# A change to a kernel

A Trainium2 kernel in raw Bass. Each change is traced through the code before it is run; then its result is given, and at the end why.

## The reference

~~~python
import numpy as np
import jax
import jax.numpy as jnp
def _softmax(x, axis=-1):
    return jax.nn.softmax(x, axis=axis)
def _gelu(x):
    return jax.nn.gelu(x, approximate=True)
def _silu(x):
    return jax.nn.silu(x)
def _sigmoid(x):
    return jax.nn.sigmoid(x)
def _layernorm(x, axis=-1, eps=1e-05):
    m = jnp.mean(x, axis=axis, keepdims=True)
    v = jnp.var(x, axis=axis, keepdims=True)
    return (x - m) / jnp.sqrt(v + eps)
def _scatter_add(tgt, idx, src, axis=0):
    return tgt.at[idx].add(src)
def _segment_sum(src, seg, n):
    return jax.ops.segment_sum(src, seg, n)
kernel_name = 'mk_adj_ffn_d1_adj_r2_43191f'
def setup_inputs(seed: int=0):
    np.random.seed(seed)
    _w = jnp.asarray
    def _rec_inputs():
        import jax
        import jax.numpy as jnp
        _gk = jax.random.key(seed)
        x = 7.22e-05 + 1 * jax.random.normal(jax.random.fold_in(_gk, 1), (2048, 256), jnp.float32)
        _a = jax.random.bernoulli(jax.random.fold_in(_gk, 2), 0.000976562, (2048, 2048))
        _a = jnp.logical_or(_a, jnp.eye(2048, dtype=bool))
        _af = _a.astype(jnp.float32)
        _af = _af * jax.random.uniform(jax.random.fold_in(_gk, 3), (2048, 2048), jnp.float32, 0.05, 1)
        adj = _af
        return (x, adj)
    x, adj = _rec_inputs()
    def _L0_gnn_setup():
        import jax, jax.numpy as jnp
        import numpy as np
        N = 8192
        F_IN = 256
        F_OUT = 256
        key = jax.random.key(seed)
        k = jax.random.split(key, 6)
        h = jax.random.normal(k[0], (N, F_IN), dtype=jnp.float32)
        adj = jax.random.uniform(k[1], (N, N), dtype=jnp.float32)
        W_neigh = jax.random.normal(k[2], (F_OUT, F_IN), dtype=jnp.float32) * (1.0 / np.sqrt(F_IN))
        b_neigh = jax.random.normal(k[3], (F_OUT,), dtype=jnp.float32) * 0.01
        W_self = jax.random.normal(k[4], (F_OUT, F_IN), dtype=jnp.float32) * (1.0 / np.sqrt(F_IN))
        b_self = jax.random.normal(k[5], (F_OUT,), dtype=jnp.float32) * 0.01
        return {'h': h, 'adj': adj, 'W_neigh': W_neigh, 'b_neigh': b_neigh, 'W_self': W_self, 'b_self': b_self}
    _L0_gnn_all = _L0_gnn_setup()
    _L0_gnn_in = {k: v for k, v in _L0_gnn_all.items() if k in ('W_neigh', 'b_neigh', 'W_self', 'b_self')}
    del _L0_gnn_all
    def _L0_ffn_setup():
        import jax, jax.numpy as jnp
        import numpy as np
        D_MODEL = 256
        N_EXPERTS = 8
        D_FF = 1024
        TOP_K = 2
        B, S = (2, 1024)
        key = jax.random.key(seed)
        ks = jax.random.split(key, 4)
        init = lambda k, shape, fan_in: jax.random.normal(k, shape, jnp.float32) / np.float32(np.sqrt(fan_in))
        return {'x': jax.random.normal(ks[0], (B, S, D_MODEL), jnp.float32), 'Wg': init(ks[1], (D_MODEL, N_EXPERTS), D_MODEL), 'bg': jnp.zeros((N_EXPERTS,), jnp.float32), 'W1': init(ks[2], (N_EXPERTS, D_MODEL, D_FF), D_MODEL), 'b1': jnp.zeros((N_EXPERTS, D_FF), jnp.float32), 'W2': init(ks[3], (N_EXPERTS, D_FF, D_MODEL), D_FF), 'b2': jnp.zeros((N_EXPERTS, D_MODEL), jnp.float32)}
    _L0_ffn_all = _L0_ffn_setup()
    _L0_ffn_in = {k: v for k, v in _L0_ffn_all.items() if k in ('Wg', 'bg', 'W1', 'b1', 'W2', 'b2')}
    del _L0_ffn_all
    return {'x': x, 'adj': adj, 'L0_gnn_W_neigh': _L0_gnn_in['W_neigh'], 'L0_gnn_b_neigh': _L0_gnn_in['b_neigh'], 'L0_gnn_W_self': _L0_gnn_in['W_self'], 'L0_gnn_b_self': _L0_gnn_in['b_self'], 'L0_ffn_Wg': _L0_ffn_in['Wg'], 'L0_ffn_bg': _L0_ffn_in['bg'], 'L0_ffn_W1': _L0_ffn_in['W1'], 'L0_ffn_b1': _L0_ffn_in['b1'], 'L0_ffn_W2': _L0_ffn_in['W2'], 'L0_ffn_b2': _L0_ffn_in['b2']}
def reference(x, adj, L0_gnn_W_neigh, L0_gnn_b_neigh, L0_gnn_W_self, L0_gnn_b_self, L0_ffn_Wg, L0_ffn_bg, L0_ffn_W1, L0_ffn_b1, L0_ffn_W2, L0_ffn_b2):
    import jax
    import jax.numpy as jnp
    def _L0_gnn_ref(h, adj, W_neigh, b_neigh, W_self, b_self):
        import jax, jax.numpy as jnp
        import numpy as np
        N = 8192
        F_IN = 256
        F_OUT = 256
        deg = jnp.sum(adj, axis=1, keepdims=True) + 1e-05
        adj_norm = adj / deg
        h_neigh = adj_norm @ h
        out = h_neigh @ W_neigh.T + b_neigh + h @ W_self.T + b_self
        return jax.nn.relu(out)
    def _L0_ffn_ref(x, Wg, bg, W1, b1, W2, b2):
        import jax, jax.numpy as jnp
        import numpy as np
        D_MODEL = 256
        N_EXPERTS = 8
        D_FF = 1024
        TOP_K = 2
        B, S = (2, 1024)
        b, s, d = x.shape
        xt = x.reshape(-1, d)
        logits = xt @ Wg + bg
        probs = jax.nn.softmax(logits, axis=-1)
        top_p, top_i = jax.lax.top_k(probs, TOP_K)
        top_p = top_p / top_p.sum(axis=-1, keepdims=True)
        T = xt.shape[0]
        combine = jnp.zeros((T, N_EXPERTS), x.dtype).at[jnp.arange(T)[:, None], top_i].add(top_p)
        h = jax.nn.relu(jnp.einsum('td,edf->etf', xt, W1) + b1[:, None, :])
        y = jnp.einsum('etf,efd->etd', h, W2) + b2[:, None, :]
        out = jnp.einsum('te,etd->td', combine, y)
        return out.reshape(b, s, d)
    x = x + _L0_gnn_ref(_layernorm(x, axis=-1), adj, L0_gnn_W_neigh, L0_gnn_b_neigh, L0_gnn_W_self, L0_gnn_b_self)
    x = x + _L0_ffn_ref(_layernorm(x, axis=-1)[None], L0_ffn_Wg, L0_ffn_bg, L0_ffn_W1, L0_ffn_b1, L0_ffn_W2, L0_ffn_b2)[0]
    return x
_drawn_inputs = setup_inputs
def setup_inputs(seed=0):
    import zlib
    import numpy as np
    out = dict(_drawn_inputs(seed))
    spreads = {'L0_ffn_bg': (0.0, 0.1), 'L0_ffn_b1': (0.0, 0.1), 'L0_ffn_b2': (0.0, 0.1)}
    factors = {'L0_gnn_b_neigh': 3.613, 'L0_gnn_b_self': 3.109}
    for name, (base, spread) in spreads.items():
        noise = np.random.default_rng([zlib.crc32(name.encode()), seed]).standard_normal(out[name].shape)
        drawn = base * np.exp(spread * noise) if base else spread * noise
        out[name] = jnp.asarray(drawn.astype(out[name].dtype))
    for name, factor in factors.items():
        out[name] = (out[name] * factor).astype(out[name].dtype)
    return out
~~~

## The kernel

This version passes the check below. Parts that the changes do not touch are left out, as marked.

~~~python
from contextlib import ExitStack
import concourse.bass as bass
from concourse import mybir
F32 = mybir.dt.float32
F32R = mybir.dt.float32r
BF16 = mybir.dt.bfloat16
I32 = mybir.dt.int32
U32 = mybir.dt.uint32
ALU = mybir.AluOpType
ACT = mybir.ActivationFunctionType
AX = mybir.AxisListType
Rows = bass.IndirectOffsetOnAxis
P = 128
EPS = 1e-5
TOPK = 2
SLOT = 2 * P
NOWHERE = float(1 << 20)
def gnn_moe_kernel(nc, x, adj_t, wn_t, ws_t, b_neigh, b_self, wg, bg, w12, b1_t, b2, out):
    N, D = x.shape
    E, F = b1_t.shape[0], b1_t.shape[1] * b1_t.shape[2]
    T = N // P
    DC = D // P
    FC = F // P
    G1 = D + 2
# ... lines 25 to 38 stand in the diff
            return ctx.enter_context(nc.sbuf_tensor(name, shape, dt))
        def sem(name):
            return ctx.enter_context(nc.semaphore(name))
        def sems(name, n=2):
            return [sem(f"{name}{j}") for j in range(n)]
        ident = sb("ident", [P, P])
        upper = sb("upper", [P, P], BF16)
# ... lines 46 to 52 stand in the diff
        bias_s = sb("bias_s", [P, D])
        bias = sb("bias", [P, D])
# ... lines 55 to 60 left out
        adj_raw = sb("adj_raw", [P, 2, N])
        split = sb("split", [P, max(4 * WW, T * (G1 + D) + 4 * N)], F32R)
# ... lines 63 to 65 left out
        zr = sb("zr", [P, RING, RW])
# ... lines 67 to 72 left out
        hot_pos = sb("hot_pos", [P, TOPK, E])
# ... lines 74 to 76 left out
        base0 = sb("base0", [P, E])
        eps = sb("eps", [P, 1])
        warm = sb("warm", [P, 2])
        slot_i = sb("slot_i", [P, RING, TOPK], I32)
        thr = sb("thr", [P, 8])
        tri = sb("tri", [P, E, E])
        iota_s = sb("iota_s", [P, NS])
        tb8 = sb("tb8", [P, 2, E, E])
        cnt = sb("cnt", [P, 3, E])
# ... lines 86 to 100 stand in the diff
        kept = sb("kept", [P, 2, 2], I32)
        zg = sb("zg", [P, 2, 2, RW])
        h_raw = sb("h_raw", [P, 2, 2 * SLOT])
        h_hi = sb("h_hi", [P, FC, SLOT], F32R)
        h_lo = sb("h_lo", [P, FC, SLOT], F32R)
        ex = sb("ex", [P, 2])
        num = sb("num", [P, 2])
        den = sb("den", [P, 2])
        coef = sb("coef", [P, 2, 2])
        y_b = sb("y_b", [P, 2 * D])
# ... lines 111 to 113 left out
        def adj_split(b, part):
            at = T * (G1 + D) + (2 * b + part) * N
            return split[:, at:at + N]
        def w_split(b, part):
            return split[:, (2 * b + part) * WW:(2 * b + part + 1) * WW]
# ... lines 119 to 125 stand in the diff
        ones_ready = sem("ones_ready")
        dve_own = sem("dve_own")
# ... lines 128 to 144 left out
        fill_ready = sem("fill_ready")
        first_fill, fill_out = sem("first_fill"), sem("fill_out")
        past_ready = sem("past_ready")
        w_in, b_in, row_in = sems("w_in"), sems("b_in"), sems("row_in")
        w_hi_ready, w_lo_ready = sem("w_hi_ready"), sem("w_lo_ready")
        zt_ps, zt_hi_ready, zt_lo_ready = sem("zt_ps"), sem("zt_hi_ready"), sem("zt_lo_ready")
        hid_ps, hid_relu, hid_hi, hid_lo = sem("hid_ps"), sem("hid_relu"), sem("hid_hi"), sem("hid_lo")
        ex_ready, coef_step = sem("ex_ready"), sem("coef_step")
        y_ps, y_biased, y_ready = sem("y_ps"), sem("y_biased"), sem("y_ready")
        y_added = sems("y_added")
        kept_ready = sem("kept_ready")
        passed = {e: sem(f"passed_{e}") for e in ("sp", "pool", "dve")}
        NQ = FC // 2
        RELUS = [2 + 6 * (q // 2) + 4 * (q % 2) for q in range(NQ)]
        CHOICE = 4
# ... lines 160 to 168 stand in the diff
                x_v = x.rearrange("(t p) d -> p t d", p=P)
                for j in range(4):
                    sp.dma_start(x_sb[:, 4 * j:4 * j + 4, :], x_v[:, 4 * j:4 * j + 4, :]).then_inc(x_in[j], 16)
                sp.dma_start(gw_raw[:, :, 0:D], wn_t.rearrange("(c p) f -> p c f", p=P)).then_inc(gw_in, 16)
                sp.dma_start(gw_raw[:, :, D:2 * D], ws_t.rearrange("(c p) f -> p c f", p=P)).then_inc(gw_in, 16)
                sp.dma_start(bias_n[:], b_neigh[None, :].to_broadcast([P, D])).then_inc(bias_in, 16)
                sp.dma_start(bias_s[:], b_self[None, :].to_broadcast([P, D])).then_inc(bias_in, 16)
                sp.dma_start(wg_sb[:], wg.rearrange("(c p) e -> p c e", p=P)).then_inc(bias_in, 16)
                sp.dma_start(bg_sb[:], bg[None, :].to_broadcast([P, E])).then_inc(bias_in, 16)
                for b in range(2):
                    sp.dma_start(adj_raw[:, b, :], adj_t[b]).then_inc(adj_in[b], 16)
# ... lines 180 to 185 stand in the diff
                def store(i, b):
                    sp.wait_ge(z_ready, i + 1)
                    sp.dma_start(out[bass.ds(i * P, P), :], x1[:, b, :]).then_inc(x1_out[b], 16)
                with sp.Fori(0, T // 2 - 2) as k:
                    for b in range(2):
                        store(2 * k + b, b)
                        sp.wait_ge(adj_lo, 4 * k + 2 * b + 6)
                        sp.dma_start(adj_raw[:, b, :], adj_t[bass.ds(2 * k + b + 4, 1)].rearrange("a p n -> (a p) n")).then_inc(adj_in[b], 16)
                for i in range(T - 4, T):
# ... lines 195 to 249 stand in the diff
            def _(pool):
                pool.memset(ones[:], 1.0).then_inc(ones_ready, 1)
                pool.memset(ident[:], 0.0)
                pool.memset(upper[:], 1.0)
                pool.memset(zr[:], 0.0)
                pool.memset(zeros[:], 0.0)
# ... lines 256 to 262 stand in the diff
                pool.iota(base0[:], [[CAP, E]], base=0, channel_multiplier=0, allow_small_or_imprecise_dtypes=True)
# ... lines 264 to 277 stand in the diff
                    for c in range(TOPK):
                        pool.wait_ge(row_out[r][c], 16 * k)
                    pool.tensor_copy(zr[:, r, TOKEN:TOKEN + 1].bitcast(I32), tokens[:, bass.ds(i, 1)])
                    pool.tensor_copy(zr[:, r, FIRST:FIRST + 1], top_i[:, b, 0:1])
                    pool.tensor_tensor(zr[:, r, DROP:DROP + 1], top[:, b, 1:2], top[:, b, 0:1], ALU.subtract).then_inc(tail_ready, 1)
# ... lines 283 to 285 left out
                    for c in range(TOPK):
                        pool.indirect_dma_start(rows, Rows(slot_i[:, r, c:c + 1], 0), zr[:, r, :],
                                                None).then_inc(row_out[r][c], 16)
                with pool.Fori(0, T // RING) as k:
                    for r in range(RING):
# ... lines 291 to 302 stand in the diff
                    for j in range(2):
# ... lines 304 to 315 stand in the diff
                act.activation(warm[:, 0:1], ones[:, 0:1], ACT.Sqrt)
                act.wait_ge(gw_in, 32)
                act.activation(gw_hi[:], gw_raw[:], ACT.Copy).then_inc(gw_split, 1)
                act.wait_ge(var_all, 1)
                act.activation(ln[:, 1, :], ln[:, 0, :], ACT.Sqrt).then_inc(std_all, 1)
                def rows_high(i, b):
                    act.wait_ge(ht_ps, i + 1)
                    act.activation(zt[:, 2 * D * b:2 * D * b + D], bank[b][:, 0:D], ACT.Copy).then_inc(ht_hi, 1)
                def features_high(i, b):
                    act.wait_ge(gs_ps, i + 1)
                    act.activation(g_hi[:, bass.ds(i, 1), 0:D], bank[2 + b][:, None, 0:D], ACT.Copy).then_inc(g_hi_ready, 1)
                def high(i, b, half, k):
                    act.wait_ge(adj_in[b], 16 * k + 16)
                    cols = slice(half * HALF, half * HALF + HALF)
                    act.activation(adj_split(b, 0)[:, cols], adj_raw[:, b, cols], ACT.Copy).then_inc(adj_hi, 1)
# ... lines 331 to 339 left out
                def root(i):
                    act.wait_ge(var_ready, i + 1)
                    act.activation(sm[:, 4:5], mv[:, 0, 1:2], ACT.Sqrt, bias=eps[:]).then_inc(std_ready, 1)
                def logits_in(i):
                    act.wait_ge(zt_r_ps, i + 1)
                    act.activation(ztf[:], bank[6][:, 0:D], ACT.Copy).then_inc(zt_r_sb, 1)
# ... lines 346 to 354 left out
                with act.Fori(1, T // 2 - 1) as k:
# ... lines 356 to 362 left out
                for i in (T - 2, T - 1):
                    logits_in(i - 1)
# ... lines 365 to 405 stand in the diff
                    if not isinstance(s, int) or s >= 2:
                        act.wait_ge(y_added[0], 16 * s - 16)
                        act.wait_ge(y_added[1], 16 * s - 16)
# ... lines 409 to 426 stand in the diff
                def link(ins):
                    own[0] += 1
                    ins.then_inc(dve_own, 1)
                    dve.wait_ge(dve_own, own[0])
                for j in range(4):
                    dve.wait_ge(x_in[j], 16)
                    for t in range(4 * j, 4 * j + 4):
                        last = dve.bn_stats(stats[:, t, :], x_sb[:, t, :])
# ... lines 435 to 437 left out
                    link(last)
                for t in range(T - 4, T):
                    last = dve.bn_aggr(mv[:, t, :], stats[:, t, :])
                link(last)
                dve.tensor_scalar(ln[:, 0, :], mv[:, :, 1], EPS, None, ALU.add).then_inc(var_all, 1)
# ... lines 443 to 448 left out
                def normed(i, b):
                    dve.tensor_scalar(hn[:, b, None, :], x_sb[:, bass.ds(i, 1), :], mv[:, bass.ds(i, 1), 0], ln[:, 3, bass.ds(i, 1)],
                                      ALU.subtract, ALU.mult).then_inc(hn_ready, 1)
# ... lines 452 to 469 left out
                def low(i, b, half, k):
                    dve.wait_ge(adj_hi, 2 * i + half + 1)
                    cols = slice(half * HALF, half * HALF + HALF)
# ... lines 473 to 522 left out
                def turn(i, r, k4, choose=True, placed=True, lows=True):
# ... lines 524 to 572 left out
                    dve.scalar_tensor_tensor(out=sm[:, 8:9], in0=sm[:, 7:8], scalar=1.5, in1=sm[:, 5:6],
                                             op0=ALU.add, op1=ALU.mult).then_inc(dve_own, 1)
# ... lines 575 to 578 left out
                    dve.tensor_scalar(zr[:, r, 0:D], x1[:, b, :], mv[:, 0, 0:1], sm[:, 8:9], ALU.subtract,
                                      ALU.mult).then_inc(z_ready, 1)
# ... lines 581 to 594 left out
                def tlink(ins):
                    tn[0] += 1
# ... lines 597 to 653 stand in the diff
                        hi = h_hi[:, 2 * q:2 * q + 2, :].rearrange("p a t -> p (a t)")
                        if q % 2 == 0:
                            dve.tensor_copy(hi, raw).then_inc(hid_hi, 1)
# ... lines 657 to 683 stand in the diff
                def rows_t(i, b):
                    pe.wait_ge(hn_ready, i + 1)
                    if not isinstance(i, int) or i >= 2:
                        pe.wait_ge(ht_lo, i - 1)
                    for c in range(DC):
                        last = pe.transpose(bank[b][:, c * P:c * P + P], hn[:, b, c * P:c * P + P], ident[:])
                    last.then_inc(ht_ps, 1)
                def products(out_ap, terms):
                    for n, (o, w, m) in enumerate(terms):
                        last = pe.matmul(o, w, m, start=(n == 0), stop=(n == len(terms) - 1), skip_group_check=True)
                    return last
# ... lines 695 to 717 left out
                def aggregate(b, j0, j1):
                    hi, lo = adj_split(b, 0), adj_split(b, 1)
                    for j in range(j0, j1):
# ... lines 721 to 723 left out
                        last = pe.matmul(bank[b][:, 0:G1], lo[:, jj], g_hi[:, j, :], start=False, stop=(j == T - 1),
                                         skip_group_check=True)
                    return last
                def transpose_z(i, r):
# ... lines 728 to 730 left out
                    for c in range(DC):
                        last = pe.transpose(bank[6][:, c * P:c * P + P], zr[:, r, c * P:c * P + P], ident[:])
                    last.then_inc(zt_r_ps, 1)
                def logits(i):
# ... lines 735 to 737 left out
                    for c in range(DC):
                        last = pe.matmul(bank[7][:, 0:E], ztf[:, c * P:c * P + P], wg_sb[:, c, :], start=(c == 0), stop=(c == DC - 1))
# ... lines 740 to 768 left out
                with pe.Fori(1, T // RING) as k:
# ... lines 770 to 776 left out
                ranks(T - 2, 0)
                ranks(T - 1, 1)
# ... lines 779 to 797 stand in the diff
                        for c in range(2):
                            o = bank[2 + q][:, c * SLOT:c * SLOT + SLOT]
                            terms = []
                            for d in range(DC):
                                f = slice(d * F + (2 * q + c) * P, d * F + (2 * q + c) * P + P)
                                t = slice(d * SLOT, d * SLOT + SLOT)
# ... lines 804 to 832 stand in the diff
    import concourse.bacc as bacc
    from concourse.bass_utils import run_bass_kernel_spmd
    x, adj, w1, b1, w2, b2 = (np.asarray(a) for a in (x, adj, L0_ffn_W1, L0_ffn_b1, L0_ffn_W2, L0_ffn_b2))
# ... lines 836 to 859 left out
~~~

## The check

Each version is built for the chip and then run in the instruction-level simulator with its race detector on. The run must end, and the outputs must be finite and agree with the reference within bounds. A version can fail by a data race, a semaphore race, a deadlock, NaN or inf, wrong values, a read of memory that it has not written, or a refusal by the build. The simulator fills memory that was never written with NaN and refuses most reads of bytes that still belong to an earlier tile. The race detector takes semaphore waits and drains, with what follows from them, as order. Queue order serves between TensorE's matmuls and transposes, except in the row-tile case below; on another engine it does not order a compute instruction's write after an earlier compute instruction's read, whatever the distance. It also counts as data races, when nothing orders them, two engines on one PSUM bank and 32-partition quadrant, reads included; two matmuls from different row tiles of one tiling mode into one bank and quadrant; and two Pool instructions in which different Q7 cores both read or both write the same 16 partitions, the cores being counted from each operand's start partition. A wait on an engine's compute instruction covers its earlier compute instructions. Most reads of SBUF or PSUM bytes last written under another tensor's name are refused, padding included.

## Change 1, to the kernel above

~~~diff
--- before.py
+++ after.py
@@ -25,14 +25,16 @@
     HALF = N // 2
     WW = DC * F + FC * D
     WCH = WW // 4
-    SLOTS = (TOPK * N + E * SLOT - 1) // SLOT
-    TURNS = (SLOTS + 1) // 2
+    MAIN = 2 * SLOT
+    FIXED = E * (MAIN // SLOT)
+    OVER = max(min(e * ((N - MAIN + SLOT - 1) // SLOT), (TOPK * N - e * MAIN + e * (SLOT - 1)) // SLOT) for e in range(1, E + 1))
+    TURNS = (OVER + 1) // 2
     NS = 2 * TURNS + 2
     RING = 4
     RW = D + 4
     TOKEN, DROP, FIRST = D, D + 1, D + 2
     assert T % RING == 0 and T >= 3 * RING and DC == 2 and FC % 2 == 0 and WCH == F
-    CAP = N + SLOT
+    CAP = N + MAIN
     rows = nc.dram_tensor("rows", (E * CAP, RW), F32, kind="Internal").ap()
     with ExitStack() as ctx:
         def sb(name, shape, dt=F32):
@@ -46,7 +48,7 @@
         ones = sb("ones", [P, P], BF16)
         iota_e = sb("iota_e", [P, E])
         tokens = sb("tokens", [P, T], I32)
-        row_no = sb("row_no", [P, 2])
+        row_no = sb("row_no", [P, MAIN // P])
         wg_sb = sb("wg_sb", [P, DC, E])
         bg_sb = sb("bg_sb", [P, E])
         bias_n = sb("bias_n", [P, D])
@@ -86,15 +88,15 @@
         ends = sb("ends", [P, 2, E])
         ge = sb("ge", [P, 3, NS, E])
         tab_f = sb("tab_f", [P, 6, NS])
-        past = sb("past", [P, NS, 2], I32)
+        past = sb("past", [P, FIXED + NS, 2], I32)
         zeros = sb("zeros", [P, RW])
         fill_at = sb("fill_at", [1, E], I32)
-        past_f = sb("past_f", [P, NS, 2])
+        past_f = sb("past_f", [P, FIXED + NS, 2])
         tab = sb("tab", [P, 2, NS], I32)
         turn_slot = sb("turn_slot", [P, TURNS])
         used = sb("used", [P, TURNS])
-        last_f = sb("last_f", [P, 1])
-        last_turn = sb("last_turn", [P, 1], I32)
+        turns_f = sb("turns_f", [P, 1])
+        turns_i = sb("turns_i", [P, 1], I32)
         w_raw = sb("w_raw", [P, 2, WW])
         b1_sb = sb("b1_sb", [P, 2, FC])
         b2_sb = sb("b2_sb", [P, 2, D])
@@ -119,7 +121,8 @@
         gw_raw = y_c[:].rearrange("p b j d -> p (b j d)").rearrange("p (c f) -> p c f", c=DC)
         gw_hi = h_hi[:, 0:FC // 2, :].rearrange("p a t -> p (a t)").rearrange("p (c f) -> p c f", c=DC)
         gw_lo = h_hi[:, FC // 2:FC, :].rearrange("p a t -> p (a t)").rearrange("p (c f) -> p c f", c=DC)
-        bank = [ctx.enter_context(nc.psum_tensor(f"bank{j}", [P, 512], F32)) for j in range(8)]
+        both = ctx.enter_context(nc.psum_tensor("both", [P, 2, 512], F32))
+        bank = [both[:, j, :] for j in range(2)] + [ctx.enter_context(nc.psum_tensor(f"bank{j}", [P, 512], F32)) for j in range(2, 8)]
         x_in = sems("x_in", 4)
         gw_in, bias_in = sem("gw_in"), sem("bias_in")
         consts = sem("consts")
@@ -160,9 +163,9 @@
         LN2 = 8
         def settle(eng, name):
             eng.sem_inc(passed[name], 1)
-        def last_of(eng):
+        def turns_of(eng):
             eng.wait_ge(table_ready, 1)
-            return eng.value_load(last_turn[0:1, 0:1], min_val=0, max_val=TURNS - 1)
+            return eng.value_load(turns_i[0:1, 0:1], min_val=0, max_val=TURNS)
         with nc.Block() as block:
             @block.sync
             def _(sp):
@@ -180,6 +183,9 @@
                 sp.dma_start(w_raw[:, 0, :], w12[0]).then_inc(w_in[0], 16)
                 sp.dma_start(b1_sb[:, 0, :], b1_t[0]).then_inc(b_in[0], 16)
                 sp.dma_start(b2_sb[:, 0, :], b2[0:1, :].to_broadcast([P, D])).then_inc(b_in[0], 16)
+                sp.wait_ge(consts, 1)
+                sp.dma_start(rows[0:MAIN, :].rearrange("(j p) w -> p j w", p=P),
+                             zeros[:, None, :].to_broadcast([P, MAIN // P, RW])).then_inc(first_fill, 16)
                 for b in range(2):
                     sp.wait_ge(adj_lo, 2 * b + 2)
                     sp.dma_start(adj_raw[:, b, :], adj_t[2 + b]).then_inc(adj_in[b], 16)
@@ -195,55 +201,66 @@
                     store(i, i % 2)
                 def load_rows(b, at):
                     sp.dma_start(zg[:, b, :, :], rows[bass.ds(at, SLOT), :].rearrange("(j p) w -> p j w", p=P)).then_inc(row_in[b], 16)
-                def first_row(s):
-                    return sp.value_load(tab[0:1, 1, bass.ds(s, 1)], min_val=0, max_val=E * CAP - SLOT)
-                def fill_after(e, done):
-                    at = sp.value_load(fill_at[0:1, e:e + 1], min_val=0, max_val=E * CAP - SLOT)
-                    sp.dma_start(rows[bass.ds(at, SLOT), :].rearrange("(j p) w -> p j w", p=P),
-                                 zeros[:, None, :].to_broadcast([P, 2, RW])).then_inc(done, 16)
-                def expert(s):
-                    return sp.value_load(tab[0:1, 0, bass.ds(s, 1)], min_val=0, max_val=E - 1)
-                def load_weights(b, e):
-                    sp.dma_start(w_raw[:, b, :], w12[bass.ds(e, 1)].rearrange("a p n -> (a p) n")).then_inc(w_in[b], 16)
+                def fill_after(e):
+                    at = sp.value_load(fill_at[0:1, e:e + 1], min_val=0, max_val=E * CAP - MAIN)
+                    sp.dma_start(rows[bass.ds(at, MAIN), :].rearrange("(j p) w -> p j w", p=P),
+                                 zeros[:, None, :].to_broadcast([P, MAIN // P, RW])).then_inc(fill_out, 16)
+                def load_weights(v, e):
+                    sp.dma_start(w_raw[:, v, :], w12[bass.ds(e, 1)].rearrange("a p n -> (a p) n")).then_inc(w_in[v], 16)
+                def load_biases(v, e):
+                    sp.dma_start(b1_sb[:, v, :], b1_t[bass.ds(e, 1)].rearrange("a p n -> (a p) n")).then_inc(b_in[v], 16)
+                    sp.dma_start(b2_sb[:, v, :], b2[bass.ds(e, 1), :].to_broadcast([P, D])).then_inc(b_in[v], 16)
+                def first_row(u):
+                    return sp.value_load(tab[0:1, 1, bass.ds(u, 1)], min_val=0, max_val=E * CAP - SLOT)
+                def expert(u):
+                    return sp.value_load(tab[0:1, 0, bass.ds(u, 1)], min_val=0, max_val=E - 1)
                 def hold(s, value):
                     sp.wait_ge(s, value)
                     settle(sp, "sp")
-                def ahead(s, b):
-                    hold(w_lo_ready, 4 * s + 4)
-                    load_weights(b, expert(s + 2))
+                def rows_free(s):
                     hold(zt_ps, s + 1)
                     hold(kept_ready, s + 1)
                     hold(coef_step, 3 * s + 3)
-                    load_rows(b, first_row(s + 2))
-                    if not isinstance(s, int) or s >= 1:
-                        hold(y_biased, s)
-                    e = expert(s + 1)
-                    sp.dma_start(b1_sb[:, 1 - b, :], b1_t[bass.ds(e, 1)].rearrange("a p n -> (a p) n")).then_inc(b_in[1 - b], 16)
-                    sp.dma_start(b2_sb[:, 1 - b, :], b2[bass.ds(e, 1), :].to_broadcast([P, D])).then_inc(b_in[1 - b], 16)
-                sp.wait_ge(fill_ready, 1)
-                fill_after(0, first_fill)
+                load_weights(1, 1)
                 for r in range(RING):
                     for c in range(TOPK):
                         sp.wait_ge(row_out[r][c], 16 * T // RING)
                 sp.wait_ge(first_fill, 16)
-                load_rows(0, 0)
-                for e in range(1, E):
-                    fill_after(e, fill_out)
-                last = last_of(sp)
-                sp.wait_ge(fill_out, 16 * (E - 1))
-                load_rows(1, first_row(1))
-                load_weights(1, expert(1))
-                for s in range(2):
-                    ahead(s, s)
-                with sp.Fori(1, TURNS) as k:
-                    with sp.If(k < last + 1):
+                for h in range(2):
+                    load_rows(h, h * SLOT)
+                sp.wait_ge(fill_ready, 1)
+                for e in range(E):
+                    if e < E - 1:
+                        fill_after(e + 1)
+                    else:
+                        fill_after(0)
+                    hold(w_lo_ready, 4 * e + 4)
+                    if e == E - 2:
+                        turns = turns_of(sp)
+                    load_weights(e % 2, e + 2 if e + 2 < E else expert(e + 2 - E))
+                    if e > 0:
+                        hold(y_biased, 2 * e)
+                    load_biases((e + 1) % 2, e + 1 if e + 1 < E else expert(0))
+                    sp.wait_ge(fill_out, 16 * e + 16)
+                    for h in range(2):
+                        rows_free(2 * e + h)
+                        load_rows(h, (e + 1) * CAP + h * SLOT if e + 1 < E else first_row(h))
+                with sp.Fori(0, TURNS) as k:
+                    with sp.If(k < turns):
                         for b in range(2):
-                            ahead(2 * k + b, b)
+                            u = 2 * k + b
+                            hold(w_lo_ready, 4 * u + 4 * E + 4)
+                            load_weights(b, expert(u + 2))
+                            hold(y_biased, u + FIXED)
+                            load_biases(1 - b, expert(u + 1))
+                            rows_free(u + FIXED)
+                            load_rows(b, first_row(u + 2))
                 for j in range(2):
-                    hold(y_added[j], 32 * last + 32)
-                hold(b_in[0], 32 * last + 64)
-                hold(w_in[1], 16 * last + 32)
-                hold(row_in[1], 16 * last + 32)
+                    hold(y_added[j], 32 * turns + 16 * FIXED)
+                for b in range(2):
+                    hold(b_in[b], 32 * turns + 16 * (E + 2 - 2 * b))
+                    hold(w_in[b], 16 * turns + 8 * (E + 2))
+                    hold(row_in[b], 16 * turns + 8 * (FIXED + 2))
                 for j in range(2):
                     sp.wait_ge(x1_out[j], 16 * T // 2)
             @block.gpsimd
@@ -256,7 +273,7 @@
                 pool.memset(tri[:], 1.0)
                 pool.memset(g_hi[:, :, D:D + 1].bitcast(F32), 1.0)
                 pool.memset(g_hi[:, :, D + 1:D + 2].bitcast(F32), 0.0)
-                pool.iota(thr[:], [[SLOT, 8]], base=0, channel_multiplier=0, allow_small_or_imprecise_dtypes=True)
+                pool.iota(thr[:], [[SLOT, 8]], base=MAIN, channel_multiplier=0, allow_small_or_imprecise_dtypes=True)
                 pool.iota(iota_s[:], [[1, NS]], base=0, channel_multiplier=0, allow_small_or_imprecise_dtypes=True)
                 pool.iota(turn_slot[:], [[2, TURNS]], base=0, channel_multiplier=0, allow_small_or_imprecise_dtypes=True)
                 pool.iota(iota_e[:], [[1, E]], base=0, channel_multiplier=0, allow_small_or_imprecise_dtypes=True)
@@ -264,14 +281,14 @@
                 pool.iota(first_rows[:], [[CAP // P, E]], base=0, channel_multiplier=0, allow_small_or_imprecise_dtypes=True)
                 pool.memset(others[:], 1.0)
                 pool.memset(eps[:], EPS)
-                pool.iota(row_no[:], [[P, 2]], base=0, channel_multiplier=1, allow_small_or_imprecise_dtypes=True)
+                pool.iota(row_no[:], [[P, MAIN // P]], base=0, channel_multiplier=1, allow_small_or_imprecise_dtypes=True)
                 pool.iota(tokens[:], [[P, T]], base=0, channel_multiplier=1).then_inc(consts, 1)
                 pool.wait_ge(consts, 1)
                 pool.affine_select(ident[:], ident[:], [[-1, P]], ALU.not_equal, 1.0, base=0, channel_multiplier=1)
                 pool.affine_select(upper[:], upper[:], [[1, P]], ALU.is_gt, 0.0, base=0, channel_multiplier=-1)
                 pool.affine_select(others[:], others[:], [[-1, P]], ALU.is_ge, 0.0, base=0, channel_multiplier=1)
-                pool.affine_select(tri[:], tri[:], [[1, E], [-1, E]], ALU.is_ge, 0.0, base=0, channel_multiplier=0)
-                pool.memset(thr[:, 0:1], -1.0).then_inc(consts, 1)
+                pool.affine_select(tri[:], tri[:], [[1, E], [-1, E]], ALU.is_ge, 0.0, base=0,
+                                   channel_multiplier=0).then_inc(consts, 1)
                 def scatter(i, r, k):
                     b = r % 2
                     pool.wait_ge(mask_ready, i + 1)
@@ -291,12 +308,14 @@
                         scatter(RING * k + r, r, k)
                 for b in range(2):
                     pool.wait_ge(x1_out[b], 16 * T // 2)
-                def add(s, b, k):
-                    pool.wait_ge(row_in[b], 16 * k + 16)
+                def keep(s, b, n):
+                    pool.wait_ge(row_in[b], 16 * n)
                     pool.tensor_tensor(kept[:, b, None, :], zg[:, b, None, :, TOKEN].bitcast(I32), past[:, bass.ds(s, 1), :],
                                        ALU.add).then_inc(kept_ready, 1)
+                def add(s, b, n):
                     for j in range(2):
                         pool.wait_ge(y_added[j], 16 * s)
+                    keep(s + 1, 1 - b, n)
                     pool.wait_ge(kept_ready, s + 1)
                     pool.wait_ge(y_ready, 2 * s + 2)
                     settle(pool, "pool")
@@ -304,12 +323,15 @@
                         pool.indirect_dma_start(out, Rows(kept[:, b, j:j + 1], 0), y_c[:, b, j, :], None,
                                                 bounds_check=N - 1, oob_is_err=False,
                                                 compute_op=ALU.add).then_inc(y_added[j], 16)
-                last = last_of(pool)
                 pool.wait_ge(past_ready, 1)
+                keep(0, 0, 1)
+                for s in range(FIXED):
+                    add(s, s % 2, (s + 1) // 2 + 1)
+                turns = turns_of(pool)
                 with pool.Fori(0, TURNS) as k:
-                    with pool.If(k < last + 1):
+                    with pool.If(k < turns):
                         for b in range(2):
-                            add(2 * k + b, b, k)
+                            add(2 * k + b + FIXED, b, k + b + FIXED // 2 + 1)
             @block.scalar
             def _(act):
                 act.wait_ge(ones_ready, 1)
@@ -365,41 +387,37 @@
                     root(i)
                 logits_in(T - 1)
                 act.activation(warm[:, 1:2], ones[:, 0:1], ACT.Exp)
-                def high_w(b, c, k):
-                    act.wait_ge(w_in[b], 16 * k + 16)
+                def high_w(v, c, n):
+                    act.wait_ge(w_in[v], 16 * n)
                     cols = slice(c * WCH, c * WCH + WCH)
-                    act.activation(w_split(b, 0)[:, cols], w_raw[:, b, cols], ACT.Copy).then_inc(w_hi_ready, 1)
+                    act.activation(w_split(v, 0)[:, cols], w_raw[:, v, cols], ACT.Copy).then_inc(w_hi_ready, 1)
                 def high_z(s):
                     act.wait_ge(zt_ps, s + 1)
                     act.activation(zt[:, 0:2 * D], bank[6][:], ACT.Copy).then_inc(zt_hi_ready, 1)
-                def slot(s, b, k):
-                    act.wait_ge(row_in[b], 16 * k + 16)
+                def slot(s, b, v, rows_n, chunks, weights_n):
+                    act.wait_ge(row_in[b], 16 * rows_n)
                     if not isinstance(s, int) or s >= 1:
                         act.wait_ge(coef_step, 3 * s)
                     act.activation(ex[:], zg[:, b, :, DROP], ACT.Exp).then_inc(ex_ready, 1)
-                    act.wait_ge(b_in[b], 32 * k + 32)
+                    act.wait_ge(b_in[v], 32 * (weights_n - v))
                     if not isinstance(s, int) or s >= 1:
                         act.wait_ge(y_ps, s)
-                    if not isinstance(s, int) or s >= 1:
-                        high_w(1 - b, 0, k + b)
+                    high_w(1 - v, chunks[0], weights_n)
                     for q in range(NQ):
                         act.wait_ge(hid_ps, NQ * s + q + 1)
                         if not isinstance(s, int) or s > 0 or q >= 2:
                             act.wait_ge(hid_lo, NQ * s + q - 1)
                         for c in range(2):
                             act.activation(h_raw[:, q % 2, c * SLOT:c * SLOT + SLOT], bank[2 + q][:, c * SLOT:c * SLOT + SLOT],
-                                           ACT.Relu, bias=b1_sb[:, b, 2 * q + c:2 * q + c + 1]).then_inc(hid_relu, 1)
+                                           ACT.Relu, bias=b1_sb[:, v, 2 * q + c:2 * q + c + 1]).then_inc(hid_relu, 1)
                             if q % 2:
                                 act.activation(h_hi[:, 2 * q + c, :], bank[2 + q][:, c * SLOT:c * SLOT + SLOT],
-                                               ACT.Relu, bias=b1_sb[:, b, 2 * q + c:2 * q + c + 1]).then_inc(hid_relu, 1)
-                        if q == 0 and (not isinstance(s, int) or s >= 1):
+                                               ACT.Relu, bias=b1_sb[:, v, 2 * q + c:2 * q + c + 1]).then_inc(hid_relu, 1)
+                        if q == 1 and (not isinstance(s, int) or s >= 1):
                             results(s - 1, 1 - b)
-                    if isinstance(s, int) and s == 0:
-                        high_w(1 - b, 0, k + b)
-                    high_w(1 - b, 1, k + b)
                     high_z(s + 1)
-                    high_w(1 - b, 2, k + b)
-                    high_w(1 - b, 3, k + b)
+                    for c in chunks[1:]:
+                        high_w(1 - v, c, weights_n)
                 def results(s, b):
                     act.wait_ge(y_biased, s + 1)
                     act.wait_ge(coef_step, 3 * s + 3)
@@ -409,18 +427,23 @@
                     for j in range(2):
                         act.activation(y_c[:, b, j, :], y_b[:, j * D:j * D + D], ACT.Copy,
                                        scale=coef[:, b, j:j + 1]).then_inc(y_ready, 1)
+                def pair(k):
+                    for v in range(2):
+                        for h in range(2):
+                            slot(4 * k + 2 * v + h, h, v, 2 * k + v + 1, (2 * h, 2 * h + 1), k + v + 1)
                 act.wait_ge(acc_done, T)
                 for c in range(4):
-                    high_w(0, c, 0)
+                    high_w(0, c, 1)
                 high_z(0)
-                for s in range(2):
-                    slot(s, s, 0)
-                last = last_of(act)
-                with act.Fori(1, TURNS) as k:
-                    with act.If(k < last + 1):
+                pair(0)
+                with act.Fori(1, E // 2) as k:
+                    pair(k)
+                turns = turns_of(act)
+                with act.Fori(0, TURNS) as k:
+                    with act.If(k < turns):
                         for b in range(2):
-                            slot(2 * k + b, b, k)
-                results(2 * last + 1, 1)
+                            slot(2 * k + b + FIXED, b, b, k + FIXED // 2 + 1, (0, 1, 2, 3), k + b + E // 2 + 1)
+                results(2 * turns + FIXED - 1, 1)
             @block.vector
             def _(dve):
                 own = [0]
@@ -597,57 +620,60 @@
                     ins.then_inc(table_own, 1)
                     dve.wait_ge(table_own, tn[0])
                 dve.wait_ge(rank_ps, T + 1)
-                dve.tensor_copy(fill_at[:], bank[5][0:1, 0:E]).then_inc(fill_ready, 1)
-                tlink(dve.tensor_tensor(cnt[:, 0, :], bank[5][:, 0:E], base0[:], ALU.subtract))
+                tlink(dve.tensor_copy(ends[:, 0, :], bank[5][:, 0:E]))
+                dve.tensor_copy(fill_at[0:1, 1:E], ends[0:1, 0, 1:E])
+                dve.tensor_scalar(fill_at[0:1, 0:1], ends[0:1, 0, 0:1], float(MAIN), None, ALU.max).then_inc(fill_ready, 1)
+                tlink(dve.tensor_tensor(cnt[:, 0, :], ends[:, 0, :], base0[:], ALU.subtract))
                 tlink(dve.tensor_tensor(tb8[:, 0], cnt[:, 0, :, None].to_broadcast([P, E, E]), thr[:, None, :].to_broadcast([P, E, 8]), ALU.is_gt))
                 tlink(dve.tensor_reduce(cnt[:, 1, :], tb8[:, 0], AX.X, ALU.add))
                 tlink(dve.tensor_tensor(tb8[:, 1], tri[:], cnt[:, 1, None, :].to_broadcast([P, E, E]), ALU.mult))
                 tlink(dve.tensor_reduce(cnt[:, 2, :], tb8[:, 1], AX.X, ALU.add))
                 dve.tensor_tensor(used[:], turn_slot[:], cnt[:, 2, E - 1:E].to_broadcast([P, TURNS]), ALU.is_lt)
                 tlink(dve.tensor_tensor(ge[:, 0], iota_s[:, :, None].to_broadcast([P, NS, E]), cnt[:, 2, None, :].to_broadcast([P, NS, E]), ALU.is_ge))
-                dve.tensor_reduce(last_f[:], used[:], AX.X, ALU.add)
+                dve.tensor_reduce(turns_f[:], used[:], AX.X, ALU.add)
                 dve.tensor_reduce(tab_f[:, 0, :], ge[:, 0], AX.X, ALU.add)
                 tlink(dve.tensor_tensor(ge[:, 1], ge[:, 0], cnt[:, 1, None, :].to_broadcast([P, NS, E]), ALU.mult))
                 tlink(dve.tensor_reduce(tab_f[:, 1, :], ge[:, 1], AX.X, ALU.add))
                 tlink(dve.tensor_tensor(tab_f[:, 2, :], iota_s[:], tab_f[:, 1, :], ALU.subtract))
-                tlink(dve.tensor_scalar(tab_f[:, 2, :], tab_f[:, 2, :], float(SLOT), None, ALU.mult))
+                tlink(dve.tensor_scalar(tab_f[:, 2, :], tab_f[:, 2, :], float(SLOT), float(MAIN), ALU.mult, ALU.add))
                 tlink(dve.scalar_tensor_tensor(out=tab_f[:, 3, :], in0=tab_f[:, 0, :], scalar=float(CAP), in1=tab_f[:, 2, :],
                                                op0=ALU.mult, op1=ALU.add))
-                dve.tensor_scalar(last_turn[:], last_f[:], -1.0, None, ALU.add)
+                dve.tensor_copy(turns_i[:], turns_f[:])
                 dve.tensor_scalar(tab[:, 0, :], tab_f[:, 0, :], float(E - 1), None, ALU.min)
                 dve.scalar_tensor_tensor(out=tab[:, 1, :], in0=tab_f[:, 0, :], scalar=float(E), in1=tab_f[:, 3, :],
                                          op0=ALU.is_lt, op1=ALU.mult).then_inc(table_ready, 1)
-                dve.tensor_copy(ends[:, 0, :], bank[5][:, 0:E])
                 tlink(dve.memset(ends[:, 1, E - 1:E], -NOWHERE))
                 tlink(dve.tensor_tensor(ends[:, 1, 0:E - 1], ends[:, 0, 1:E], ends[:, 0, 0:E - 1], ALU.subtract))
                 tlink(dve.tensor_tensor(ge[:, 2], ge[:, 0], ends[:, 1, None, :].to_broadcast([P, NS, E]), ALU.mult))
                 tlink(dve.tensor_reduce(tab_f[:, 4, :], ge[:, 2], AX.X, ALU.add))
                 tlink(dve.scalar_tensor_tensor(out=tab_f[:, 5, :], in0=tab_f[:, 4, :], scalar=ends[:, 0, 0:1], in1=tab_f[:, 3, :],
                                                op0=ALU.add, op1=ALU.subtract))
-                tlink(dve.tensor_tensor(past_f[:], row_no[:, None, :].to_broadcast([P, NS, 2]),
+                dve.tensor_tensor(past_f[:, 0:FIXED, :].rearrange("p (e h) j -> p e (h j)", e=E),
+                                  row_no[:, None, :].to_broadcast([P, E, MAIN // P]),
+                                  cnt[:, 0, :, None].to_broadcast([P, E, MAIN // P]), ALU.is_ge)
+                tlink(dve.tensor_tensor(past_f[:, FIXED:FIXED + NS, :], row_no[:, None, 0:2].to_broadcast([P, NS, 2]),
                                         tab_f[:, 5, :, None].to_broadcast([P, NS, 2]), ALU.is_ge))
                 dve.tensor_scalar(past[:], past_f[:], NOWHERE, None, ALU.mult).then_inc(past_ready, 1)
-                def low_w(b, c, s):
-                    dve.wait_ge(w_hi_ready, 4 * s + c + 1)
+                def low_w(v, c, w):
+                    dve.wait_ge(w_hi_ready, 4 * w + c + 1)
                     cols = slice(c * WCH, c * WCH + WCH)
-                    dve.tensor_tensor(w_split(b, 1)[:, cols], w_raw[:, b, cols], w_split(b, 0)[:, cols],
+                    dve.tensor_tensor(w_split(v, 1)[:, cols], w_raw[:, v, cols], w_split(v, 0)[:, cols],
                                       ALU.subtract).then_inc(w_lo_ready, 1)
                 def low_z(s):
                     dve.wait_ge(zt_hi_ready, s + 1)
                     dve.tensor_tensor(zt[:, 2 * D:4 * D], bank[6][:], zt[:, 0:2 * D], ALU.subtract).then_inc(zt_lo_ready, 1)
-                def slot(s, b):
+                def slot(s, b, v, w, chunks, expert):
                     dve.wait_ge(ex_ready, s + 1)
                     if not isinstance(s, int) or s >= 2:
                         dve.wait_ge(y_ready, 2 * s - 2)
-                    dve.scalar_tensor_tensor(out=num[:], in0=zg[:, b, :, FIRST], scalar=tab_f[:, 0, bass.ds(s, 1)], in1=ex[:],
+                    dve.scalar_tensor_tensor(out=num[:], in0=zg[:, b, :, FIRST], scalar=expert, in1=ex[:],
                                              op0=ALU.is_equal, op1=ALU.max)
                     dve.tensor_scalar(den[:], ex[:], 1.0, None, ALU.add).then_inc(coef_step, 1)
                     dve.wait_ge(coef_step, 3 * s + 1)
                     dve.reciprocal(den[:], den[:]).then_inc(coef_step, 1)
                     dve.wait_ge(coef_step, 3 * s + 2)
                     dve.tensor_tensor(coef[:, b, :], den[:], num[:], ALU.mult).then_inc(coef_step, 1)
-                    if not isinstance(s, int) or s >= 1:
-                        low_w(1 - b, 0, s + 1)
+                    low_w(1 - v, chunks[0], w + 1)
                     for q in range(NQ):
                         dve.wait_ge(hid_relu, RELUS[-1] * s + RELUS[q])
                         raw = h_raw[:, q % 2, :]
@@ -657,27 +683,29 @@
                             dve.wait_ge(hid_hi, NQ // 2 * s + q // 2 + 1)
                         dve.tensor_tensor(h_lo[:, 2 * q:2 * q + 2, :].rearrange("p a t -> p (a t)"), raw, hi,
                                           ALU.subtract).then_inc(hid_lo, 1)
-                    if isinstance(s, int) and s == 0:
-                        low_w(1 - b, 0, s + 1)
-                    low_w(1 - b, 1, s + 1)
                     low_z(s + 1)
-                    low_w(1 - b, 2, s + 1)
-                    low_w(1 - b, 3, s + 1)
+                    for c in chunks[1:]:
+                        low_w(1 - v, c, w + 1)
                     dve.wait_ge(y_ps, s + 1)
                     if not isinstance(s, int) or s >= 1:
                         dve.wait_ge(y_ready, 2 * s)
-                    dve.tensor_tensor(y_b[:].rearrange("p (j d) -> p j d", j=2), bank[b][:].rearrange("p (j d) -> p j d", j=2),
-                                      b2_sb[:, b, None, :].to_broadcast([P, 2, D]), ALU.add).then_inc(y_biased, 1)
+                    dve.tensor_tensor(y_b[:].rearrange("p (j d) -> p j d", j=2), both[:, :, 0:D],
+                                      b2_sb[:, v, None, :].to_broadcast([P, 2, D]), ALU.add).then_inc(y_biased, 1)
+                def pair(k):
+                    for v in range(2):
+                        for h in range(2):
+                            slot(4 * k + 2 * v + h, h, v, 2 * k + v, (2 * h, 2 * h + 1), iota_e[:, bass.ds(2 * k + v, 1)])
                 for c in range(4):
                     low_w(0, c, 0)
                 low_z(0)
-                for s in range(2):
-                    slot(s, s)
-                last = last_of(dve)
-                with dve.Fori(1, TURNS) as k:
-                    with dve.If(k < last + 1):
+                pair(0)
+                with dve.Fori(1, E // 2) as k:
+                    pair(k)
+                turns = turns_of(dve)
+                with dve.Fori(0, TURNS) as k:
+                    with dve.If(k < turns):
                         for b in range(2):
-                            slot(2 * k + b, b)
+                            slot(2 * k + b + FIXED, b, b, 2 * k + b + E, (0, 1, 2, 3), tab_f[:, 0, bass.ds(2 * k + b, 1)])
             @block.tensor
             def _(pe):
                 pe.wait_ge(consts, 2)
@@ -779,19 +807,19 @@
                 pe.wait_ge(hot_used, T)
                 pe.matmul(bank[5][:, 0:E], others[:], mask[:, 1, :], start=False, stop=True,
                           skip_group_check=True).then_inc(rank_ps, 1)
-                def transpose_slot(s, b, k):
-                    pe.wait_ge(row_in[b], 16 * k + 16)
+                def transpose_slot(s, b, n):
+                    pe.wait_ge(row_in[b], 16 * n)
                     if not isinstance(s, int) or s >= 1:
                         pe.wait_ge(zt_lo_ready, s)
                     for j in range(2):
                         for c in range(DC):
                             last = pe.transpose(bank[6][:, c * SLOT + j * P:c * SLOT + j * P + P], zg[:, b, j, c * P:c * P + P], ident[:])
                     last.then_inc(zt_ps, 1)
-                def slot(s, b, k):
-                    w_hi, w_lo = w_split(b, 0), w_split(b, 1)
+                def slot(s, b, v, w, next_rows):
+                    w_hi, w_lo = w_split(v, 0), w_split(v, 1)
                     z_hi, z_lo = zt[:, 0:2 * D], zt[:, 2 * D:4 * D]
                     pe.wait_ge(zt_lo_ready, s + 1)
-                    pe.wait_ge(w_lo_ready, 4 * s + 2)
+                    pe.wait_ge(w_lo_ready, 4 * w + 2)
                     for q in range(NQ):
                         if not isinstance(s, int) or s >= 1:
                             pe.wait_ge(hid_relu, RELUS[-1] * (s - 1) + RELUS[q])
@@ -804,29 +832,34 @@
                                 terms += [(o, w_hi[:, f], z_hi[:, t]), (o, w_hi[:, f], z_lo[:, t]), (o, w_lo[:, f], z_hi[:, t])]
                             last = products(o, terms)
                         last.then_inc(hid_ps, 1)
-                    transpose_slot(s + 1, 1 - b, k + b)
-                    pe.wait_ge(w_lo_ready, 4 * s + 4)
-                    if not isinstance(s, int) or s >= 2:
-                        pe.wait_ge(y_biased, s - 1)
-                    for j in range(2):
-                        o = bank[b][:, j * D:j * D + D]
-                        t = slice(j * P, j * P + P)
-                        for c in range(FC):
-                            if j == 0 and c % 2 == 0:
-                                pe.wait_ge(hid_lo, NQ * s + c // 2 + 1)
-                            d = slice(DC * F + c * D, DC * F + c * D + D)
+                    transpose_slot(s + 1, 1 - b, next_rows)
+                    pe.wait_ge(w_lo_ready, 4 * w + 4)
+                    if not isinstance(s, int) or s >= 1:
+                        pe.wait_ge(y_biased, s)
+                    for c in range(FC):
+                        if c % 2 == 0:
+                            pe.wait_ge(hid_lo, NQ * s + c // 2 + 1)
+                        d = slice(DC * F + c * D, DC * F + c * D + D)
+                        for j in range(2):
+                            o = bank[j][:, 0:D]
+                            t = slice(j * P, j * P + P)
                             pe.matmul(o, h_hi[:, c, t], w_hi[:, d], start=(c == 0), stop=False, skip_group_check=True)
                             pe.matmul(o, h_hi[:, c, t], w_lo[:, d], start=False, stop=False, skip_group_check=True)
                             last = pe.matmul(o, h_lo[:, c, t], w_hi[:, d], start=False, stop=(c == FC - 1), skip_group_check=True)
                     last.then_inc(y_ps, 1)
-                transpose_slot(0, 0, 0)
-                for s in range(2):
-                    slot(s, s, 0)
-                last = last_of(pe)
-                with pe.Fori(1, TURNS) as k:
-                    with pe.If(k < last + 1):
+                def pair(k):
+                    for v in range(2):
+                        for h in range(2):
+                            slot(4 * k + 2 * v + h, h, v, 2 * k + v, 2 * k + v + h + 1)
+                transpose_slot(0, 0, 1)
+                pair(0)
+                with pe.Fori(1, E // 2) as k:
+                    pair(k)
+                turns = turns_of(pe)
+                with pe.Fori(0, TURNS) as k:
+                    with pe.If(k < turns):
                         for b in range(2):
-                            slot(2 * k + b, b, k)
+                            slot(2 * k + b + FIXED, b, b, 2 * k + b + E, k + b + FIXED // 2 + 1)
 def kernel(x, adj, L0_gnn_W_neigh, L0_gnn_b_neigh, L0_gnn_W_self, L0_gnn_b_self, L0_ffn_Wg, L0_ffn_bg,
            L0_ffn_W1, L0_ffn_b1, L0_ffn_W2, L0_ffn_b2):
     import numpy as np
~~~

### Trace

1. Hunks in order.
- Constants: MAIN, FIXED, OVER, TURNS, NS, CAP.
- Shapes: `row_no`, `past`, `past_f`; `turns_f` and `turns_i` replace `last_f` and `last_turn`.
- PSUM: banks 0 and 1 become views of `both`. `last_of` becomes `turns_of`.
- SP: early zero fill of `rows[0:MAIN]` on `first_fill`; new load schedule over `w_in`, `b_in`, `row_in`, `fill_out`; new tail holds.
- Pool: `thr`, `row_no`, `consts`; `keep` is split from `add`.
- ACT: `slot` and `pair`, with weight chunks divided over two slots and `results` moved to q == 1.
- DVE: `ends`, `fill_at`, table, `past`, `slot`, and the y read across both banks.
- PE: `slot` writes its y halves to banks 0 and 1.

2. Constants. N=2048, E=8, SLOT=256, MAIN=512, FIXED=16, CAP=2560. OVER takes min(6e, (4096-257e)//256): e=1 gives 6, e=2 gives min(12,13)=12, e=3 gives 12. So OVER=12, TURNS=6, NS=14. The highest table read is `expert(u + 2)` with u=11, index 13, inside 14. `past` is read up to 2*5+1+16+1=28, inside 30. The highest `fill_at` is 7*2560+2048=19968, which equals E*CAP-MAIN. Bounds close.

3. Table. `thr` is 512, 768, ..., 2304. A count of 2048 exceeds six of them, and (2048-512)/256=6. `tri` gives inclusive sums, and `used` counts 0,2,4.. below the total, so `turns` is the total halved and rounded up. `tab_f[2]` is (u - before)*256+512. Unused entries give expert 7 and row 0. The `past_f` view [P,8,4] matches `row_no` with 4 columns, row h*256+j*128+p. `ends` is linked before `fill_at` reads it. `consts` still reaches 2: the memset that raised it is gone, and the `tri` select raises it now. Closed.

4. Weight counts. Buffer 0 gets the initial load plus e=0,2,4,6, giving 5. Buffer 1 gets `load_weights(1, 1)` plus e=1,3,5,7, giving 5. The tail waits 8*(E+2)=80=5*16. ACT in `pair(0)`: v=0 waits `w_in[1]` for 16, v=1 waits `w_in[0]` for 32, which is expert 2 loaded at e=0. In overflow k=0, b=0 waits `w_in[1]` for 16*5, and b=1 waits `w_in[0]` for 16*6, the load made in that turn. `b_in[0]`: 2 initial DMAs plus 2 for each of the 4 odd e give 160=16*10. `b_in[1]` gives 128=16*8. Overflow wants 32*(k+5) for both, met by `load_biases(1, expert(1))` on buffer 1. Counts agree.

5. Row counts. Each `row_in` gets 1+8=9 in the fixed part, and the tail wants 8*18=144. PE after slot s=15 wants `row_in[0]` at 9, and overflow b=1 wants k+10, the load of that turn. `keep(2k + 18, 0, k + 10)` agrees.

6. Can the prefetches deadlock? Slot s+1's transposes of rows s+2 need `rows_free(s)`: `zt_ps` s+1, `kept_ready` s+1, `coef_step` 3s+3. `keep(s)` runs in `add(s-1)` after `y_added` of s-2, which needs `results(s-2)` in ACT slot s-1. Nothing there needs rows s+2. DVE's y add of slot s-1 needs `y_ready` 2s-2, from that same `results(s-2)` at q == 1, whose `y_biased` s-1 is already raised in DVE slot s-2. No cycle.

7. Reuse of `w_split(1 - v)`. Its last reader is slot s-1 when h=0, and ACT waits `y_ps, s` before `high_w`. At s=0 the aliased adjacency splits are covered by `act.wait_ge(acc_done, T)`. `zt` is overwritten after `zt_ps` s+2, which PE raises after its hidden matmuls.

8. PSUM. One matmul output is `bank[j][:, 0:D]`, 1 KiB in its own bank, and each bank's group starts once at c=0. DVE reads `both[:, :, 0:D]` after `y_ps` s+1, and PE writes again after `y_biased` s. The Trainium skill (PSUM) forbids two engines on one bank and quadrant; these waits separate them. A DVE input spanning two banks is one PSUM tensor input, with `b2_sb` the other. Legal.

9. `kept[:, 1-b]` is rewritten in `add(s)` after both `y_added` reach 16*s, so the DMA of s-1 has finished reading it. Closed.

10. Late fills. For e=0..6 `fill_after(e + 1)` starts at that expert's end, after every `row_out` wait, and `fill_out` 16e+16 precedes `load_rows`. At e=7 `fill_after(0)` starts at max(end0, 512), ends at 2560 at most, and is waited before overflow rows load. Closed.

11. Early fill. SP issues `sp.dma_start(rows[0:MAIN, :]..., zeros...).then_inc(first_fill, 16)` after `consts` 1, so `zeros` is written. Its destination is rows 0..511 of `rows`. Who else writes them? `pool.indirect_dma_start(rows, Rows(slot_i[:, r, c:c + 1], 0), zr[:, r, :], None)` writes expert 0's tokens from row 0. Must the fill land before the first scatter? Yes: a late zero would erase a token row, and the two writes overlap in DRAM.

12. Which wait orders them? The printed waiter is `sp.wait_ge(first_fill, 16)`, placed after all `row_out` waits. It orders the fill and scatters before `load_rows(0, 0)`, not against each other. The printed pool waits in `scatter` are `mask_ready` and `row_out[r][c]` at 16*k, which is 0 in the first trip. Three lines of `scatter` are left out and unchanged. Could one be a `first_fill` wait? Before the change, `first_fill` was raised only after `fill_ready`, which DVE gives after `rank_ps` T+1 and all its turns. Those turns rewrite `zr[:, r, 0:D]` in a ring of 4, which must follow earlier scatters. A scatter waiting on `first_fill` would have closed a cycle in the version that passes. The same holds for any unchanged wait upstream of the scatters, and the hunk offsets leave no room for unseen additions.

13. Could queue order help? The fill precedes adjacency loads 2 and 3 and the x1 stores on SP. The scatters run from Pool. The Trainium skill (DMA: Bandwidth & Descriptors) says that completion is not FIFO per issuing engine and that only the full semaphore count shows landed data. A later adjacency load's completion therefore does not cover the fill. Row blocks 0 and 1 are requested before the fill anyway.

14. Does the overlap exist with these inputs? Expert 0's scatter starts at row 0, and with 4096 assignments over 8 experts its count is near 512 on average, so rows inside 0..511 are written. In time the fill (0.5 MiB) would probably land well before token block 0 has been aggregated and gated, so values would probably be right. The detector judges by order, and none is found.

15. Weighing. Counts, tables, PSUM and the new schedule close. The one open place is the DRAM write-write pair: the early zero fill on SP against the expert 0 scatters on Pool, with `first_fill` awaited only after both. The forecast is a data race, with some doubt because parts of `scatter` and its upstream waits are not printed.

Verdict before the run: it fails with a data race (chance of passing: 27 in 100).

### Result

The version passed the check. It also gave the right result on a Trainium2 chip.

## Why change 1 passed

A near version gave wrong values:

~~~text
output 0 (2048, 256): relative error 9.758e-02 (under 2e-2 is asked for); farthest at (162, 208): -0.7343370318412781 for 0.28774410486221313
~~~

From that version to this one:

~~~diff
--- before.py
+++ after.py
@@ -122,5 +122,6 @@
         gw_hi = h_hi[:, 0:FC // 2, :].rearrange("p a t -> p (a t)").rearrange("p (c f) -> p c f", c=DC)
         gw_lo = h_hi[:, FC // 2:FC, :].rearrange("p a t -> p (a t)").rearrange("p (c f) -> p c f", c=DC)
-        bank = [ctx.enter_context(nc.psum_tensor(f"bank{j}", [P, 512], F32)) for j in range(8)]
+        both = ctx.enter_context(nc.psum_tensor("both", [P, 2, 512], F32))
+        bank = [both[:, j, :] for j in range(2)] + [ctx.enter_context(nc.psum_tensor(f"bank{j}", [P, 512], F32)) for j in range(2, 8)]
         x_in = sems("x_in", 4)
         gw_in, bias_in = sem("gw_in"), sem("bias_in")
@@ -689,5 +690,5 @@
                     if not isinstance(s, int) or s >= 1:
                         dve.wait_ge(y_ready, 2 * s)
-                    dve.tensor_tensor(y_b[:].rearrange("p (j d) -> p j d", j=2), bank[b][:].rearrange("p (j d) -> p j d", j=2),
+                    dve.tensor_tensor(y_b[:].rearrange("p (j d) -> p j d", j=2), both[:, :, 0:D],
                                       b2_sb[:, v, None, :].to_broadcast([P, 2, D]), ALU.add).then_inc(y_biased, 1)
                 def pair(k):
@@ -834,6 +835,6 @@
                     transpose_slot(s + 1, 1 - b, next_rows)
                     pe.wait_ge(w_lo_ready, 4 * w + 4)
-                    if not isinstance(s, int) or s >= 2:
-                        pe.wait_ge(y_biased, s - 1)
+                    if not isinstance(s, int) or s >= 1:
+                        pe.wait_ge(y_biased, s)
                     for c in range(FC):
                         if c % 2 == 0:
@@ -841,5 +842,5 @@
                         d = slice(DC * F + c * D, DC * F + c * D + D)
                         for j in range(2):
-                            o = bank[b][:, j * D:j * D + D]
+                            o = bank[j][:, 0:D]
                             t = slice(j * P, j * P + P)
                             pe.matmul(o, h_hi[:, c, t], w_hi[:, d], start=(c == 0), stop=False, skip_group_check=True)
~~~

The change turns the y products inside out: `for c in range(FC)` is now outside and `for j in range(2)` inside, so the groups for both row halves are open together, each starting at `start=(c == 0)`.

The deciding rule is the Trainium skill's (PSUM): a first matmul clears the written-bits of its whole 2 KiB bank in the quadrants it writes, and a matmul without the flag overwrites where the bit is clear.

The near version had `o = bank[b][:, j * D:j * D + D]`. At c=0, half 1's start cleared half 0's bits. At c=1, half 0's first product overwrote its c=0 sum, so half 0 lost one of eight chunks in every slot. Half 1 kept all eight. That gives finite, moderately wrong values: relative error 9.758e-02. The skill says that this raises no error.

Here `o = bank[j][:, 0:D]` puts each half in its own bank, and DVE reads `both[:, :, 0:D]`. Each slot now reuses both banks, so PE waits `y_biased, s` instead of `s - 1`. Before the change j was the outer loop: half 0 had finished when half 1 started, and cleared bits harmed nothing.

The trace in hindsight. The forecast rested on steps 11 to 15. Step 13 said that a later adjacency load's completion "does not cover the fill". The skill's DMA page says that each engine's semaphore increment lands only after every earlier write from that SDMA engine; its warning concerns a later transfer on fewer engines. The fill and the loads of `adj_t[2 + b]` both have an outer dim of 128 and, by the page's rule, use 16 engines, so a load's full count does cover the earlier fill. Whether the first scatter follows such a load stands in lines left out, so step 12's missing `first_fill` wait did not establish a race. How the checker orders this pair is not shown.

Step 8 reached the safe layout, "in its own bank", but never named the swapped loops or the bit clearing that makes separate banks necessary. The printed `start=(c == 0)` under an inner j loop would have shown it.

To carry over. When a loop swap leaves two accumulation groups open at once, check that two groups which both use a start flag do not share a PSUM bank and quadrant. Before calling an unawaited DMA unordered, compare its engines with those of later awaited DMAs on the same queue.
